# Order of the vector engine's work within one turn of the last feed-forward stage (ffn1)

A Trainium2 kernel in raw Bass, reviewed for correctness before it was run.

## The reference

~~~python
import numpy as np
import jax
import jax.numpy as jnp
def _softmax(x, axis=-1):
    return jax.nn.softmax(x, axis=axis)
def _gelu(x):
    return jax.nn.gelu(x, approximate=True)
def _silu(x):
    return jax.nn.silu(x)
def _sigmoid(x):
    return jax.nn.sigmoid(x)
def _layernorm(x, axis=-1, eps=1e-05):
    m = jnp.mean(x, axis=axis, keepdims=True)
    v = jnp.var(x, axis=axis, keepdims=True)
    return (x - m) / jnp.sqrt(v + eps)
def _scatter_add(tgt, idx, src, axis=0):
    return tgt.at[idx].add(src)
def _segment_sum(src, seg, n):
    return jax.ops.segment_sum(src, seg, n)
kernel_name = 'mk_seq_postln_d2_jaxref_r8_9afc93'
def setup_inputs(seed: int=0):
    np.random.seed(seed)
    _w = jnp.asarray
    def _L0_attn_setup():
        import jax, jax.numpy as jnp
        import numpy as np
        NUM_HEADS = 16
        HIDDEN = 256
        HEAD_DIM = HIDDEN // NUM_HEADS
        ROTARY_DIM = HEAD_DIM // 4
        ROPE_BASE = 10000.0
        def _rope_angles(seq_len, dtype=jnp.float32):
            inv_freq = 1.0 / ROPE_BASE ** (jnp.arange(0, ROTARY_DIM, 2, dtype=dtype) / ROTARY_DIM)
            t = jnp.arange(seq_len, dtype=dtype)
            freqs = jnp.einsum('s,d->sd', t, inv_freq)
            emb = jnp.concatenate([freqs, freqs], axis=-1)
            return (jnp.cos(emb), jnp.sin(emb))
        def _rotate_half(x):
            x1, x2 = jnp.split(x, 2, axis=-1)
            return jnp.concatenate([-x2, x1], axis=-1)
        key = jax.random.key(seed)
        k1, k2, k3 = jax.random.split(key, 3)
        B, S = (2, 256)
        scale_qkv = 1.0 / np.sqrt(HIDDEN)
        return {'hidden_states': jax.random.normal(k1, (B, S, HIDDEN), dtype=jnp.float32), 'w_qkv': jax.random.normal(k2, (HIDDEN, 3 * HIDDEN), dtype=jnp.float32) * scale_qkv, 'b_qkv': jnp.zeros((3 * HIDDEN,), dtype=jnp.float32), 'w_out': jax.random.normal(k3, (HIDDEN, HIDDEN), dtype=jnp.float32) * scale_qkv, 'b_out': jnp.zeros((HIDDEN,), dtype=jnp.float32)}
    _L0_attn_in = _L0_attn_setup()
    def _L0_ffn_setup():
        import jax, jax.numpy as jnp
        import numpy as np
        import math
        B, S, D = (2, 256, 256)
        P = 4
        PW = 2
        L = 2
        STD = 0.02
        EPS = 1e-05
        def _layer_norm(x, g, b):
            m = jnp.mean(x, axis=-1, keepdims=True)
            v = jnp.mean(jnp.square(x - m), axis=-1, keepdims=True)
            return (x - m) * jax.lax.rsqrt(v + EPS) * g + b
        key = jax.random.key(seed)
        ks = jax.random.split(key, 16)
        n = lambda k, shape: jax.random.normal(k, shape, dtype=jnp.float32) * STD
        inp = {'x': jax.random.normal(ks[0], (B, S, D), dtype=jnp.float32), 'amp_w': n(ks[1], (D, D)), 'amp_b': jnp.zeros((D,), jnp.float32), 'ph_w': n(ks[2], (D, D)), 'ph_b': jnp.zeros((D,), jnp.float32), 'ent_w': n(ks[3], (L, D, P * D)), 'ent_b': jnp.zeros((L, P * D), jnp.float32), 'ent_pw': n(ks[4], (L, P * D, D)), 'ent_pb': jnp.zeros((L, D), jnp.float32), 'path_w': n(ks[5], (L, PW, D, D)), 'path_b': jnp.zeros((L, PW, D), jnp.float32), 'phase': jax.random.normal(ks[6], (L, PW, D), dtype=jnp.float32), 'ln3_g': jnp.ones((L, D), jnp.float32), 'ln3_b': jnp.zeros((L, D), jnp.float32), 'ln4_g': jnp.ones((L, D), jnp.float32), 'ln4_b': jnp.zeros((L, D), jnp.float32)}
        return inp
    _L0_ffn_in = _L0_ffn_setup()
    def _L1_attn_setup():
        import jax, jax.numpy as jnp
        import numpy as np
        B, T, C, H = (4, 512, 256, 16)
        Dh = C // H
        def _feature_map(x):
            return jax.nn.elu(x) + 1.0
        key = jax.random.key(seed)
        ks = jax.random.split(key, 7)
        s = 0.02
        return {'x': jax.random.normal(ks[0], (B, T, C), dtype=jnp.float32), 'cos': jax.random.uniform(ks[1], (T, Dh), dtype=jnp.float32), 'sin': jax.random.uniform(ks[2], (T, Dh), dtype=jnp.float32), 'Wq': jax.random.normal(ks[3], (C, C), dtype=jnp.float32) * s, 'Wk': jax.random.normal(ks[4], (C, C), dtype=jnp.float32) * s, 'Wv': jax.random.normal(ks[5], (C, C), dtype=jnp.float32) * s, 'Wo': jax.random.normal(ks[6], (C, C), dtype=jnp.float32) * s}
    _L1_attn_in = _L1_attn_setup()
    def _L1_ffn_setup():
        import jax, jax.numpy as jnp
        import numpy as np
        N_BLOCKS = 6
        DIM = 256
        HIDDEN = 4 * DIM
        LN_EPS = 1e-05
        W_SCALE = 0.02
        def _block(x, w1, b1, w2, b2):
            h = jax.nn.gelu(jnp.einsum('bsd,hd->bsh', x, w1) + b1, approximate=False)
            return jnp.einsum('bsh,dh->bsd', h, w2) + b2 + x
        def _layernorm(x, g, b):
            mu = jnp.mean(x, axis=-1, keepdims=True)
            var = jnp.mean(jnp.square(x - mu), axis=-1, keepdims=True)
            return (x - mu) * jax.lax.rsqrt(var + LN_EPS) * g + b
        key = jax.random.key(seed)
        ks = jax.random.split(key, 4)
        x = jax.random.normal(ks[0], (4, 256, DIM), dtype=jnp.float32)
        W1 = jax.random.normal(ks[1], (N_BLOCKS, HIDDEN, DIM), dtype=jnp.float32) * W_SCALE
        B1 = jnp.zeros((N_BLOCKS, HIDDEN), dtype=jnp.float32)
        W2 = jax.random.normal(ks[2], (N_BLOCKS, DIM, HIDDEN), dtype=jnp.float32) * W_SCALE
        B2 = jnp.zeros((N_BLOCKS, DIM), dtype=jnp.float32)
        LN_G = jnp.ones((N_BLOCKS - 1, DIM), dtype=jnp.float32)
        LN_B = jnp.zeros((N_BLOCKS - 1, DIM), dtype=jnp.float32)
        return {'x': x, 'W1': W1, 'B1': B1, 'W2': W2, 'B2': B2, 'LN_G': LN_G, 'LN_B': LN_B}
    _L1_ffn_in = _L1_ffn_setup()
    _d = {'L0_attn_hidden_states': _L0_attn_in['hidden_states'], 'L0_attn_w_qkv': _L0_attn_in['w_qkv'], 'L0_attn_b_qkv': _L0_attn_in['b_qkv'], 'L0_attn_w_out': _L0_attn_in['w_out'], 'L0_attn_b_out': _L0_attn_in['b_out'], 'L0_ffn_amp_w': _L0_ffn_in['amp_w'], 'L0_ffn_amp_b': _L0_ffn_in['amp_b'], 'L0_ffn_ph_w': _L0_ffn_in['ph_w'], 'L0_ffn_ph_b': _L0_ffn_in['ph_b'], 'L0_ffn_ent_w': _L0_ffn_in['ent_w'], 'L0_ffn_ent_b': _L0_ffn_in['ent_b'], 'L0_ffn_ent_pw': _L0_ffn_in['ent_pw'], 'L0_ffn_ent_pb': _L0_ffn_in['ent_pb'], 'L0_ffn_path_w': _L0_ffn_in['path_w'], 'L0_ffn_path_b': _L0_ffn_in['path_b'], 'L0_ffn_phase': _L0_ffn_in['phase'], 'L0_ffn_ln3_g': _L0_ffn_in['ln3_g'], 'L0_ffn_ln3_b': _L0_ffn_in['ln3_b'], 'L0_ffn_ln4_g': _L0_ffn_in['ln4_g'], 'L0_ffn_ln4_b': _L0_ffn_in['ln4_b'], 'L1_attn_cos': _L1_attn_in['cos'], 'L1_attn_sin': _L1_attn_in['sin'], 'L1_attn_Wq': _L1_attn_in['Wq'], 'L1_attn_Wk': _L1_attn_in['Wk'], 'L1_attn_Wv': _L1_attn_in['Wv'], 'L1_attn_Wo': _L1_attn_in['Wo'], 'L1_ffn_W1': _L1_ffn_in['W1'], 'L1_ffn_B1': _L1_ffn_in['B1'], 'L1_ffn_W2': _L1_ffn_in['W2'], 'L1_ffn_B2': _L1_ffn_in['B2'], 'L1_ffn_LN_G': _L1_ffn_in['LN_G'], 'L1_ffn_LN_B': _L1_ffn_in['LN_B']}
    _x0 = _d['L0_attn_hidden_states']
    _d['L0_attn_hidden_states'] = jax.random.normal(jax.random.fold_in(jax.random.key(seed), 1), (4, 512, 256), dtype=_x0.dtype)
    del _x0
    return _d
def reference(L0_attn_hidden_states, L0_attn_w_qkv, L0_attn_b_qkv, L0_attn_w_out, L0_attn_b_out, L0_ffn_amp_w, L0_ffn_amp_b, L0_ffn_ph_w, L0_ffn_ph_b, L0_ffn_ent_w, L0_ffn_ent_b, L0_ffn_ent_pw, L0_ffn_ent_pb, L0_ffn_path_w, L0_ffn_path_b, L0_ffn_phase, L0_ffn_ln3_g, L0_ffn_ln3_b, L0_ffn_ln4_g, L0_ffn_ln4_b, L1_attn_cos, L1_attn_sin, L1_attn_Wq, L1_attn_Wk, L1_attn_Wv, L1_attn_Wo, L1_ffn_W1, L1_ffn_B1, L1_ffn_W2, L1_ffn_B2, L1_ffn_LN_G, L1_ffn_LN_B):
    def _L0_attn_ref(hidden_states, w_qkv, b_qkv, w_out, b_out):
        import jax, jax.numpy as jnp
        import numpy as np
        NUM_HEADS = 16
        HIDDEN = 256
        HEAD_DIM = HIDDEN // NUM_HEADS
        ROTARY_DIM = HEAD_DIM // 4
        ROPE_BASE = 10000.0
        def _rope_angles(seq_len, dtype=jnp.float32):
            inv_freq = 1.0 / ROPE_BASE ** (jnp.arange(0, ROTARY_DIM, 2, dtype=dtype) / ROTARY_DIM)
            t = jnp.arange(seq_len, dtype=dtype)
            freqs = jnp.einsum('s,d->sd', t, inv_freq)
            emb = jnp.concatenate([freqs, freqs], axis=-1)
            return (jnp.cos(emb), jnp.sin(emb))
        def _rotate_half(x):
            x1, x2 = jnp.split(x, 2, axis=-1)
            return jnp.concatenate([-x2, x1], axis=-1)
        B, S, H = hidden_states.shape
        qkv = jnp.einsum('bsh,hf->bsf', hidden_states, w_qkv) + b_qkv
        qkv = qkv.reshape(B, S, NUM_HEADS, 3 * HEAD_DIM)
        q = jnp.transpose(qkv[..., :HEAD_DIM], (0, 2, 1, 3))
        k = jnp.transpose(qkv[..., HEAD_DIM:2 * HEAD_DIM], (0, 2, 1, 3))
        v = jnp.transpose(qkv[..., 2 * HEAD_DIM:], (0, 2, 1, 3))
        cos, sin = _rope_angles(S, q.dtype)
        q_rot, q_pass = (q[..., :ROTARY_DIM], q[..., ROTARY_DIM:])
        k_rot, k_pass = (k[..., :ROTARY_DIM], k[..., ROTARY_DIM:])
        q_rot = q_rot * cos + _rotate_half(q_rot) * sin
        k_rot = k_rot * cos + _rotate_half(k_rot) * sin
        q = jnp.concatenate([q_rot, q_pass], axis=-1)
        k = jnp.concatenate([k_rot, k_pass], axis=-1)
        scores = jnp.einsum('bhqd,bhkd->bhqk', q, k)
        causal = jnp.tril(jnp.ones((S, S), dtype=bool))
        scores = jnp.where(causal, scores, jnp.float32(-jnp.inf).astype(scores.dtype))
        probs = jax.nn.softmax(scores, axis=-1)
        attn = jnp.einsum('bhqk,bhkd->bhqd', probs, v)
        attn = jnp.transpose(attn, (0, 2, 1, 3)).reshape(B, S, H)
        return jnp.einsum('bsh,hf->bsf', attn, w_out) + b_out
    def _L0_ffn_ref(x, amp_w, amp_b, ph_w, ph_b, ent_w, ent_b, ent_pw, ent_pb, path_w, path_b, phase, ln3_g, ln3_b, ln4_g, ln4_b):
        import jax, jax.numpy as jnp
        import numpy as np
        import math
        B, S, D = (2, 256, 256)
        P = 4
        PW = 2
        L = 2
        STD = 0.02
        EPS = 1e-05
        def _layer_norm(x, g, b):
            m = jnp.mean(x, axis=-1, keepdims=True)
            v = jnp.mean(jnp.square(x - m), axis=-1, keepdims=True)
            return (x - m) * jax.lax.rsqrt(v + EPS) * g + b
        amp = jax.nn.sigmoid(x @ amp_w + amp_b)
        ph = jnp.tanh(x @ ph_w + ph_b) * math.pi
        h = (jnp.cos(ph) + jnp.sin(ph)) * amp
        for l in range(L):
            e = h @ ent_w[l] + ent_b[l]
            ent = e @ ent_pw[l] + ent_pb[l]
            h = _layer_norm(h + ent, ln3_g[l], ln3_b[l])
            t = jnp.einsum('bsd,pdf->pbsf', h, path_w[l]) + path_b[l][:, None, None, :]
            mod = jnp.cos(phase[l]) + jnp.sin(phase[l])
            interf = jnp.sum(t * mod[:, None, None, :], axis=0)
            h = _layer_norm(h + interf, ln4_g[l], ln4_b[l])
        return h
    def _L1_attn_ref(x, cos, sin, Wq, Wk, Wv, Wo):
        import jax, jax.numpy as jnp
        import numpy as np
        B, T, C, H = (4, 512, 256, 16)
        Dh = C // H
        def _feature_map(x):
            return jax.nn.elu(x) + 1.0
        b, t, c = x.shape
        h, dh = (H, c // H)
        def proj(W):
            y = jnp.einsum('btc,oc->bto', x, W)
            return y.reshape(b, t, h, dh).transpose(0, 2, 1, 3)
        q = _feature_map(proj(Wq))
        k = _feature_map(proj(Wk))
        v = proj(Wv)
        kv = jnp.einsum('bhtd,bhte->bhde', k, v)
        z = 1.0 / (jnp.einsum('bhtd,bhd->bht', q, k.sum(axis=2)) + 1e-06)
        out = jnp.einsum('bhtd,bhde,bht->bhte', q, kv, z)
        out = out.transpose(0, 2, 1, 3).reshape(b, t, c)
        return jnp.einsum('btc,oc->bto', out, Wo)
    def _L1_ffn_ref(x, W1, B1, W2, B2, LN_G, LN_B):
        import jax, jax.numpy as jnp
        import numpy as np
        N_BLOCKS = 6
        DIM = 256
        HIDDEN = 4 * DIM
        LN_EPS = 1e-05
        W_SCALE = 0.02
        def _block(x, w1, b1, w2, b2):
            h = jax.nn.gelu(jnp.einsum('bsd,hd->bsh', x, w1) + b1, approximate=False)
            return jnp.einsum('bsh,dh->bsd', h, w2) + b2 + x
        def _layernorm(x, g, b):
            mu = jnp.mean(x, axis=-1, keepdims=True)
            var = jnp.mean(jnp.square(x - mu), axis=-1, keepdims=True)
            return (x - mu) * jax.lax.rsqrt(var + LN_EPS) * g + b
        for i in range(N_BLOCKS):
            x = _block(x, W1[i], B1[i], W2[i], B2[i])
            if i < N_BLOCKS - 1:
                x = _layernorm(x, LN_G[i], LN_B[i])
        return x
    x = L0_attn_hidden_states
    x = _layernorm(x + _L0_attn_ref(x, L0_attn_w_qkv, L0_attn_b_qkv, L0_attn_w_out, L0_attn_b_out), axis=-1)
    x = _layernorm(x + _L0_ffn_ref(x, L0_ffn_amp_w, L0_ffn_amp_b, L0_ffn_ph_w, L0_ffn_ph_b, L0_ffn_ent_w, L0_ffn_ent_b, L0_ffn_ent_pw, L0_ffn_ent_pb, L0_ffn_path_w, L0_ffn_path_b, L0_ffn_phase, L0_ffn_ln3_g, L0_ffn_ln3_b, L0_ffn_ln4_g, L0_ffn_ln4_b), axis=-1)
    x = _layernorm(x + _L1_attn_ref(x, L1_attn_cos, L1_attn_sin, L1_attn_Wq, L1_attn_Wk, L1_attn_Wv, L1_attn_Wo), axis=-1)
    x = _layernorm(x + _L1_ffn_ref(x, L1_ffn_W1, L1_ffn_B1, L1_ffn_W2, L1_ffn_B2, L1_ffn_LN_G, L1_ffn_LN_B), axis=-1)
    return x
_drawn_inputs = setup_inputs
def setup_inputs(seed=0):
    import zlib
    import numpy as np
    out = dict(_drawn_inputs(seed))
    spreads = {'L0_attn_b_qkv': (0.0, 0.1),
     'L0_attn_b_out': (0.0, 0.1),
     'L0_ffn_amp_b': (0.0, 0.1),
     'L0_ffn_ph_b': (0.0, 0.1),
     'L0_ffn_ent_b': (0.0, 0.1),
     'L0_ffn_ent_pb': (0.0, 0.1),
     'L0_ffn_path_b': (0.0, 0.1),
     'L0_ffn_ln3_g': (1.0, 0.2),
     'L0_ffn_ln3_b': (0.0, 0.1),
     'L0_ffn_ln4_g': (1.0, 0.2),
     'L0_ffn_ln4_b': (0.0, 0.1),
     'L1_ffn_B1': (0.0, 0.1),
     'L1_ffn_B2': (0.0, 0.1),
     'L1_ffn_LN_G': (1.0, 0.2),
     'L1_ffn_LN_B': (0.0, 0.1)}
    factors = {}
    for name, (base, spread) in spreads.items():
        noise = np.random.default_rng([zlib.crc32(name.encode()), seed]).standard_normal(out[name].shape)
        drawn = base * np.exp(spread * noise) if base else spread * noise
        out[name] = jnp.asarray(drawn.astype(out[name].dtype))
    for name, factor in factors.items():
        out[name] = (out[name] * factor).astype(out[name].dtype)
    return out
~~~

## The kernel before

This version passed the check below.

Parts that the change does not touch are left out, as marked.

~~~python
from contextlib import ExitStack
import numpy as np
import concourse.bass as bass
from concourse import mybir
ALU = mybir.AluOpType
ACT = mybir.ActivationFunctionType
F32 = mybir.dt.float32
F32R = mybir.dt.float32r
I32 = mybir.dt.int32
P = 128
B, S, D = 4, 512, 256
RT = S // P
KC = D // P
NT = B * RT
H, DH = 16, 16
PAIRS = H // 2
SLOT = 64
STAGES = 4
M0 = 1024
MC0 = M0 // P
BLOCKS = 6
HID = 1024
FC = HID // P
EPS = 1e-5
MASKED = -1e30
ROUND_MAGIC = 1.5 * 2.0 ** 23
TWO_PI = (6.28125, float(np.float32(2 * np.pi - 6.28125)),
          float(2 * np.pi - 6.28125 - np.float64(np.float32(2 * np.pi - 6.28125))))
PI_F32 = float(np.float32(np.pi))
G_COL = 4 + 2 * MC0 + BLOCKS * FC
B_COL = G_COL + (BLOCKS - 1) * KC
BIAS_COLS = B_COL + (BLOCKS - 1) * KC
STAGE_ORDER = (1, 3, 0, 2)
# ... lines 34 to 49 left out
RSTD_STEPS = 11
RSQRT_MAGIC = 0x5F1FFFF9
STEP_2 = (0.703952253, 2.38924456)
STEP_3 = 0.375
VAR_FACTOR = 1.0 / (STEP_2[0] * STEP_3) ** 2
# ... lines 55 to 109 left out
def sb(stack, nc, name, shape, dt=F32):
    return stack.enter_context(nc.sbuf_tensor(name, shape, dt))
def sems(stack, nc, names):
    return {n: stack.enter_context(nc.semaphore(n)) for n in names.split()}
def build(nc, A, out):
    g = Shared()
    top = ExitStack()
    with top:
        g.ps = top.enter_context(nc.psum_tensor("ps", [P, 8, 512], F32))
# ... lines 119 to 141 left out
        g.x3_dram = nc.dram_tensor("x3_kept", (B, S, D), F32, kind="Internal").ap()
# ... lines 143 to 165 left out
def prep(nc, A, g):
    ps, ident, pre = g.ps, g.ident, g.pre
    stack = ExitStack()
    with stack:
# ... lines 170 to 271 left out
        def _(v):
# ... lines 273 to 303 left out
            for n in range(STAGES):
# ... lines 305 to 318 left out
                else:
                    l = n - 2
                    if l == 0:
                        for k, ((high, low), lo) in enumerate(L1_SPLIT):
                            v.wait_ge(s["a_h"], 1 + k + 1)
                            v.tensor_tensor(low[:, :, lo:lo + D], raw_l1[:, k, :, :], high[:, :, lo:lo + D].bitcast(F32),
                                            ALU.subtract).then_inc(s["v_l"], 1)
                    v.wait_ge(s["p_prod"], l + 1)
# ... lines 327 to 344 left out
J_ORDER = (0, 3, 1, 2)
UNIT_AT = ((0, 0, "project", 0), (0, 2, "project", 1), (0, 3, "stack", 0), (1, 0, "project", 2),
           (1, 1, "stack", 1), (1, 2, "project", 3), (1, 3, "stack", 2), (2, 1, "stack", 3))
VALUES_AT = {(1, 0): (0, 1), (1, 1): (2,), (1, 3): (3,)}
PREVIOUS = ((2, 2, "att_T", 0), (2, 3, "att_T", 1), (3, 2, "out", 0), (3, 3, "out", 1),
            (6, 2, "next_T", 0), (6, 3, "next_T", 1))
AHEAD = ((3, 0, "x_T", 0), (3, 1, "x_T", 1))
def work_table(when):
    rows = [(p, r, kind, (1, t)) for p, r, kind, t in UNIT_AT]
    if when != "last":
        rows += [(p + 4, r, kind, (0, t)) for p, r, kind, t in UNIT_AT] + list(AHEAD)
    if when != "first":
        rows += PREVIOUS
    return {(p, r): (kind, arg) for p, r, kind, arg in sorted(rows, key=lambda row: row[:2])}
def exchange_list(when):
    table, uses = work_table(when), []
    for p in range(PAIRS):
        for r in range(RT):
# ... lines 363 to 365 left out
            if kind == "stack":
                uses.append((kind, arg))
            if r == 2 and p % 2 and (p > 1 or when != "first"):
                uses.append(("group", (p - 3) // 2))
    return uses
class Uses:
    def __init__(self, before, per_entry, after):
        self.before, self.after = before, after
        self.lists = {when: per_entry(when) for when in ("first", "loop", "last")}
    def number(self, i, when, key):
        if when == "before":
            return self.before.index(key) + 1
        if when == "first":
            return len(self.before) + self.lists["first"].index(key) + 1
        start = len(self.before) + len(self.lists["first"])
        if when == "after":
            return start + (B - 2) * len(self.lists["loop"]) + len(self.lists["last"]) + self.after.index(key) + 1
        return (i - 1) * len(self.lists["loop"]) + start + self.lists[when].index(key) + 1
WORK = Uses([("x_T", 0), ("x_T", 1)] + [(kind, (0, t)) for _, _, kind, t in UNIT_AT],
            lambda when: list(work_table(when).values()), [row[2:] for row in PREVIOUS])
EXCHANGE = Uses([("stack", (0, t)) for t in range(RT)] + [("neg", 0)], exchange_list, [("group", -1)])
def attention0(nc, A, g):
    ps, ident, ident_r, xn = g.ps, g.ident, g.ident_r, g.xn
    x_in, x_res = g.hs[:, 0, :, :], g.hs[:, 1, :, :]
    GROUPS = H // 4
    UH = H // 2
    UC = 3 * D // 2
    UP = UH // 2
    COLS = [S - P * i for i in range(RT)]
    OFF = [sum(COLS[:i]) for i in range(RT)]
    stack = ExitStack()
    with stack:
# ... lines 398 to 434 left out
        def entries(eng, entry):
            entry(0, "first")
            with eng.Fori(1, B - 1) as i:
                entry(i, "loop")
# ... lines 439 to 445 left out
        def _(sp):
# ... lines 447 to 467 left out
            def entry(i, when):
# ... lines 469 to 471 left out
                for p in range(PAIRS):
                    if p < PAIRS - 1 or when != "last":
                        max_row(i, when, p + 1)
                    if p == 4 and when != "first":
                        sp.wait_ge(s["v_work"], WORK.number(i, when, ("out", 1)) + 1)
                        sp.dma_start(x_res, x_dram[:, i, :, :]).then_inc(s["xres_in"], 16)
# ... lines 478 to 480 left out
        def _(pool):
# ... lines 482 to 517 left out
            def entry(i, when):
# ... lines 519 to 521 left out
                for p in range(PAIRS):
                    for r in range(RT):
# ... lines 524 to 528 left out
                        if (p % UP, r) in VALUES_AT and (u or when != "last"):
# ... lines 530 to 532 left out
                            for t in VALUES_AT[p % UP, r]:
                                values(i, u, t)
                        if when != "first" and (p, r) == (PAIRS - 1, 0):
                            keep(i - 1)
                        if when != "first" and (p, r) == (PAIRS - 1, 2):
                            residual_bias(i)
                if when == "loop":
# ... lines 540 to 547 left out
        def _(act):
# ... lines 549 to 587 left out
            def entry(i, when):
                table = work_table(when)
                before = (None, None)
                for p in range(PAIRS):
                    for r in range(RT):
                        exponentials(i, p, r)
                        if r == RT - 1 and p % 2 == 0 and (p or when != "first"):
                            copy_outputs(i, when, p // 2 - 1, ("neg", p + 1))
                        kind, arg = table.get((p, r), (None, None))
# ... lines 597 to 614 left out
        def _(pe):
# ... lines 616 to 702 left out
            def entry(i, when):
                table = work_table(when)
                for p in range(PAIRS):
                    for r in range(RT):
# ... lines 707 to 712 left out
                        if p and p % 2 == 0:
                            value_pass(i, p // 2 - 1, r)
                        elif p == 0 and when != "first":
                            value_pass(i - 1, GROUPS - 1, r)
                        score_pass(i, p, r)
                        if (p, r) in table:
                            use_work(i, when, *table[p, r])
                        if r == 2 and p % 2 and (p > 1 or when != "first"):
                            transpose_outputs(i, when, (p - 3) // 2)
            use_work(-1, "before", "x_T", 0)
# ... lines 723 to 740 left out
        def _(v):
# ... lines 742 to 771 left out
            def take_outputs(i, when, q):
# ... lines 773 to 777 left out
                v.tensor_tensor(
                    att[:, :, 4 * q * DH:4 * (q + 1) * DH].rearrange("p t (h d) -> p t h d", h=4),
                    o[:, :, :, 0:DH], bcast(inv[:, :, :], 3, [P, RT, 4, DH]), ALU.mult).then_inc(s["ex_read"], 1)
            def low(i, when, kind, c):
                b = i + 1 if kind == "x_T" else i - 1
                v.wait_ge(s[{"x_T": "a_xT", "att_T": "a_attT", "next_T": "a_nT"}[kind]], KC * b + c + 1)
# ... lines 784 to 821 left out
            def entry(i, when):
# ... lines 823 to 828 left out
                for n, (p, r) in enumerate(slots):
# ... lines 830 to 837 left out
                    if kind in ("x_T", "att_T", "next_T"):
                        low(i, when, kind, arg)
                    kind, arg = table.get(slots[n - 2], (None, None)) if n >= 2 else (None, None)
                    if kind == "project":
                        stack_low(i, *arg)
                    kind, arg = table.get((p, r), (None, None))
                    if kind in ("project", "stack", "out"):
                        take_work(i, when, kind, arg)
                    if r == 2 and p % 2 and (p > 1 or when != "first"):
                        take_outputs(i, when, (p - 3) // 2)
                    if r == RT - 1:
                        if p + 2 < PAIRS:
                            negate(i, p + 2)
                        elif when != "last":
                            negate(i + 1, p + 2 - PAIRS)
                    if (p, r) == (4, 0) and when != "first":
                        norm = normalise(i, when)
                    next(norm, None)
# ... lines 856 to 859 left out
            for c in range(KC):
                low(-1, "before", "x_T", c)
            v.wait_ge(s["wsplit_h"], 1)
            v.tensor_tensor(wqkv_l[:, :, :], raw_qkv, wqkv_h[:, :, :].bitcast(F32),
# ... lines 864 to 879 left out
            for c in range(KC):
                low(B, "after", "att_T", c)
            for half in range(2):
                take_work(B, "after", "out", half)
            for _ in normalise(B, "after"):
                pass
            for c in range(KC):
                low(B, "after", "next_T", c)
            chain.settle()
def wave_ffn(nc, A, g):
    ps, ident, xn, hs = g.ps, g.ident, g.xn, g.hs
    LAST = STAGES - 1
    stack = ExitStack()
    with stack:
# ... lines 894 to 905 left out
        TURN = ((0, (0, 3)), (1, (1, 0)), (2, (1, 1)), (3, (1, 2)))
# ... lines 907 to 1041 left out
        def _(v):
# ... lines 1043 to 1060 left out
            def moments(st, b):
# ... lines 1062 to 1065 left out
                statistics(banks(b), b % 2, s["v_scale"])
            def low(st, b):
                for c in range(KC):
                    v.wait_ge(s["a_th"], st * 2 * B + 2 * b + c + 1)
# ... lines 1070 to 1073 left out
            with v.Fori(0, LAST) as st:
                chain.enter(st, RSTD_STEPS * B)
                for b, (later, done) in TURN:
                    low(st, b)
                    moments(st + later, done)
            chain.leave(LAST)
# ... lines 1080 to 1082 left out
            for b in range(B):
# ... lines 1084 to 1092 left out
                if b >= 2:
                    low(LAST, b - 2)
            low(LAST, B - 2)
            low(LAST, B - 1)
def attention1(nc, A, g):
    ps, ident, hs = g.ps, g.ident, g.hs
    UNITS = KC + RT
    NUM = P + P // DH
# ... lines 1101 to 1342 left out
def ffn1(nc, A, g, out):
    ps, ident, xn, hs = g.ps, g.ident, g.xn, g.hs
    LAST = BLOCKS - 1
    HB = B * FC
    stack = ExitStack()
    with stack:
# ... lines 1349 to 1415 left out
        def _(pe):
# ... lines 1417 to 1419 left out
                    pe.wait_ge(s["v_x3"], 1)
                else:
                    src, at = xn[:, b % 2, :, :], KC * turn_of(i, b)
                    pe.wait_ge(s["v_norm"], turn_of(i, b))
                    pe.wait_ge(s["a_T"], at)
                for c in range(KC):
                    if i is not None:
                        pe.wait_ge(s["v_T"], at - KC + c + 1)
                    for t in range(RT):
                        mm = pe.transpose(ps[:, 6 + c, t * P:(t + 1) * P], src[:, t, c * P:(c + 1) * P], ident[:, :])
                    mm.then_inc(s["p_T"], 1)
            def hidden(i, b):
                for f in range(FC):
                    n = b * FC + f
                    if f == 0:
                        if not isinstance(i, int) or i or b == B - 1:
                            pe.wait_ge(s["v_T"], KC * (turn_of(i, b) - B + 1))
                    if b == 0 and f % 2 == 0 and (not isinstance(i, int) or i):
                        pe.wait_ge(s["v_w"], i * 8 - 4 + f // 2 + 1)
                    if not isinstance(i, int) or i * HB + n >= 4:
                        pe.wait_ge(s["a_g"], i * HB + n - 3)
                    k = 0
                    for c in range(KC):
                        for w, x in ((w1_h, g.xT_h), (w1_h, g.xT_l), (w1_l, g.xT_h)):
                            mm = pe.matmul(ps[:, n % 4, :], w[:, c, f * P:(f + 1) * P], x[:, b, c, :],
                                           start=(k == 0), stop=(k == 5))
                            k += 1
                    mm.then_inc(s["p_hid"], 1)
            def output(i, b):
                pe.wait_ge(s["v_gl"], i * HB + (b + 1) * FC)
                if b == 0:
                    pe.wait_ge(s["v_w"], i * 8 + 4)
                if not isinstance(i, int) or i or b:
                    pe.wait_ge(s["v_sum"], turn_of(i, b) - 1)
                for t in range(RT):
                    k = 0
                    for f in range(FC):
                        for x, w in ((G_h, w2_h), (G_h, w2_l), (G_l, w2_h)):
                            mm = pe.matmul(ps[:, 4 + t // 2, (t % 2) * D:(t % 2 + 1) * D],
                                           x[:, b % 2, f, t * P:(t + 1) * P], w[:, f, :],
                                           start=(k == 0), stop=(k == 3 * FC - 1))
                            k += 1
                mm.then_inc(s["p_out"], 1)
            def turn(i, when):
                hidden(i, 0)
                if when != "first":
                    output(i - 1, 3)
                    transposes(i - 1, 2)
                hidden(i, 1)
                output(i, 0)
                transposes(i - 1 if when != "first" else None, 3)
                hidden(i, 2)
                output(i, 1)
                hidden(i, 3)
                if when != "last":
                    transposes(i, 0)
                output(i, 2)
                if when != "last":
                    transposes(i, 1)
            turn(0, "first")
            with pe.Fori(1, LAST) as i:
                turn(i, "loop")
            turn(LAST, "last")
            output(LAST, 3)
        @block.scalar
        def _(act):
            def weight_high(i, w):
                if w == 0:
                    act.wait_ge(w2_in, (i + 2) * 16)
                    if not isinstance(i, int) or i:
                        act.wait_ge(s["p_out"], i * B)
                elif w == 4:
                    act.wait_ge(w1_in, (i + 3) * 16)
                act.activation(weight_piece(w, w1_h, w2_h), weight_piece(w, g.w1_raw, g.w2_raw), ACT.Copy
                               ).then_inc(s["a_w"], 1)
            def high(i, b):
                for c in range(KC):
                    if i is None:
                        act.wait_ge(s["p_T"], c + 1)
                        act.activation(g.xT_h[:, b, c, :], ps[:, 6 + c, :], ACT.Copy).then_inc(s["a_T"], 1)
                        continue
                    at = KC * turn_of(i, b)
                    gain = g.bias_col[:, bass.ds(G_COL + i * KC + c, 1)]
                    offset = g.bias_col[:, bass.ds(B_COL + i * KC + c, 1)]
                    act.wait_ge(s["p_T"], at + c + 1)
                    act.wait_ge(s["v_T"], at - KC + c + 1)
                    act.sem_inc(g.carrier["a_carrier"], 1)
                    act.activation(xT32[:, c, :], ps[:, 6 + c, :], ACT.Identity, bias=offset, scale=gain)
                    act.activation(g.xT_h[:, b, c, :], ps[:, 6 + c, :], ACT.Identity, bias=offset, scale=gain
                                   ).then_inc(s["a_T"], 1)
            def gelu(i, b, f):
                n = b * FC + f
                bias = g.bias_col[:, bass.ds(4 + 2 * MC0 + i * FC + f, 1)]
                act.wait_ge(s["p_hid"], i * HB + n + 1)
                if not isinstance(i, int) or i * HB + n >= 4:
                    act.wait_ge(s["v_gl"], i * HB + n - 3)
                if f == 0 and (not isinstance(i, int) or turn_of(i, b) > 2):
                    act.wait_ge(s["p_out"], turn_of(i, b) - 2)
                act.sem_inc(g.carrier["a_carrier"], 1)
                act.activation(G32[:, n % 4, :], ps[:, n % 4, :], ACT.Gelu, bias=bias)
                act.activation(G_h[:, b % 2, f, :], ps[:, n % 4, :], ACT.Gelu, bias=bias).then_inc(s["a_g"], 1)
            def turn(i, when):
                for f in range(FC):
                    gelu(i, 0, f)
                if when != "first":
                    high(i - 1, 1)
                for f in range(FC):
                    if f < 4:
                        weight_high(i, f)
                    gelu(i, 1, f)
                if when != "first":
                    high(i - 1, 2)
                for f in range(FC):
                    gelu(i, 2, f)
                high(i - 1 if when != "first" else None, 3)
                for f in range(FC):
                    gelu(i, 3, f)
                    if f % 2 and when != "last":
                        weight_high(i, 4 + f // 2)
                if when != "last":
                    high(i, 0)
            turn(0, "first")
            with act.Fori(1, LAST) as i:
                turn(i, "loop")
            turn(LAST, "last")
        @block.vector
        def _(v):
            chain = Chain(v, s["v_chain"])
            def weight_low(i, w):
                v.wait_ge(s["a_w"], i * 8 + w + 1)
                v.tensor_tensor(weight_piece(w, w1_l, w2_l), weight_piece(w, g.w1_raw, g.w2_raw),
                                weight_piece(w, w1_h, w2_h).bitcast(F32), ALU.subtract).then_inc(s["v_w"], 1)
            def low(i, b):
                for c in range(KC):
                    if i is None:
                        v.wait_ge(s["a_T"], c + 1)
                        src = ps[:, 6 + c, :]
                    else:
                        v.wait_ge(s["a_T"], KC * turn_of(i, b) + c + 1)
                        src = xT32[:, c, :]
                    v.tensor_tensor(g.xT_l[:, b, c, :], src, g.xT_h[:, b, c, :].bitcast(F32),
                                    ALU.subtract).then_inc(s["v_T"], 1)
            def gelu_low(i, b, f):
                n = b * FC + f
                v.wait_ge(s["a_g"], i * HB + n + 1)
                v.tensor_tensor(G_l[:, b % 2, f, :], G32[:, n % 4, :], G_h[:, b % 2, f, :].bitcast(F32),
                                ALU.subtract).then_inc(s["v_gl"], 1)
            def residual(i, b):
                v.wait_ge(s["p_out"], turn_of(i, b))
                if not isinstance(i, int) or i or b == B - 1:
                    v.wait_ge(s["g_res"], turn_of(i, b) - B + 1)
                if not isinstance(i, int) or i or b:
                    v.wait_ge(s["v_norm"], turn_of(i, b) - 1)
                v.tensor_tensor(g.rsum[:, :, :], ps[:, 4:6, :].rearrange("p a (b c) -> p (a b) c", c=D),
                                g.x_a[:, b * RT:(b + 1) * RT, :], ALU.add).then_inc(s["v_sum"], 1)
            def norm(i, b, last):
                v.wait_ge(s["v_sum"], turn_of(i, b))
                if last:
                    v.wait_ge(s[f"x3_in{b // 2}"], 16)
                    kept = (g.w1_raw[:, :, :].rearrange("p a (b d) -> p (a b) d", d=D) if b < 2 else
                            g.w2_raw[:, :, :])
                    chain.step(v.tensor_tensor(g.rsum[:, :, :], g.rsum[:, :, :],
                                               kept[:, b % 2 * RT:(b % 2 + 1) * RT, :], ALU.add))
                    chain.settle()
                steps = rstd_steps(v, chain, g.lnw, [g.rsum[:, k, :] for k in range(RT)], g.lnw["y"][:, :])
                for _ in steps:
                    yield
                chain.settle()
                if last and b >= 2:
                    v.wait_ge(s[f"y_out{b % 2}"], 16)
                elif not isinstance(i, int) or turn_of(i, b) > 2:
                    v.wait_ge(s["p_T"], KC * (turn_of(i, b) - 1))
                    v.wait_ge(s["g_mul"], turn_of(i, b) - 2)
                for k in range(RT):
                    ins = v.tensor_scalar(xn[:, b % 2, k, :], g.rsum[:, k, :], g.lnw["mv"][:, k, 0:1],
                                          g.lnw["y"][:, k:k + 1], ALU.subtract, ALU.mult)
                ins.then_inc(s["v_norm"], 1)
            def gelu_lows(i, b, steps, pieces=()):
                for f in range(FC):
                    gelu_low(i, b, f)
                    for at, w in pieces:
                        if at == f:
                            weight_low(i, w)
                    next(steps, None)
                    next(steps, None)
                for _ in steps:
                    pass
            def turn(i, when):
                last = when == "last"
                if when != "first":
                    residual(i - 1, 2)
                gelu_lows(i, 0, norm(i - 1, 2, False) if when != "first" else iter(()))
                if when != "first":
                    low(i - 1, 1)
                    residual(i - 1, 3)
                gelu_lows(i, 1, norm(i - 1, 3, False) if when != "first" else iter(()),
                          [(f, f) for f in range(4)])
                if when != "first":
                    low(i - 1, 2)
                residual(i, 0)
                gelu_lows(i, 2, norm(i, 0, last))
                residual(i, 1)
                low(i - 1 if when != "first" else None, 3)
                gelu_lows(i, 3, norm(i, 1, last), [] if last else [(2 * k + 1, 4 + k) for k in range(4)])
                if not last:
                    low(i, 0)
            layernorm(v, chain, g.lnw, g.rsum, x3_last, s["v_x3"])
            v.wait_ge(s["v_x3"], 1)
            turn(0, "first")
            with v.Fori(1, LAST) as i:
                chain.enter(i - 1, RSTD_STEPS * B)
                turn(i, "loop")
            chain.leave(LAST - 1)
            turn(LAST, "last")
            for b in (2, 3):
                residual(LAST, b)
                for _ in norm(LAST, b, True):
                    pass
TRANSPOSED = ("L0_ffn_ent_w", "L1_attn_Wq", "L1_attn_Wk", "L1_attn_Wv", "L1_attn_Wo", "L1_ffn_W1", "L1_ffn_W2")
UNUSED = ("L1_attn_cos", "L1_attn_sin")
def laid_out(inputs):
    arrays = {}
    for name, value in inputs.items():
        if name in TRANSPOSED:
            arrays[name + "_T"] = np.ascontiguousarray(np.swapaxes(np.asarray(value), -1, -2))
        elif name not in UNUSED:
            arrays[name] = np.ascontiguousarray(value)
    return {**arrays, **shape_constants()}
def shape_constants():
    q = np.arange(P)
    kmask = np.where(q[:, None] > q[None, :], np.float32(MASKED), np.float32(0))
    qmask = np.zeros((P, S), np.float32)
    qmask[:, S - P:] = kmask.T
    inv_freq = (np.float32(1.0) / np.float32(10000.0) ** (np.arange(0, 4, 2, dtype=np.float32) / np.float32(4)))
    angle = np.arange(S, dtype=np.float32)[:, None] * inv_freq[None, :].astype(np.float32)
    angle = np.concatenate([angle, angle], axis=1)
    sign = np.array([-1, -1, 1, 1], np.float32)
    rope = np.stack([np.cos(angle), np.sin(angle) * sign]).astype(np.float32)
    rope = rope.reshape(2, RT, P, 4).transpose(2, 0, 1, 3)
    heads = (q[:, None] // DH == q[None, :] // DH).astype(np.float32)
    column = (q[:, None] // DH == np.arange(P // DH)[None, :]).astype(np.float32)
    return {"c_ident": np.eye(P, dtype=np.float32), "c_kmask": kmask, "c_qmask": qmask,
            "c_rope": np.ascontiguousarray(rope), "c_blocks": np.concatenate([heads, column], axis=1)}
def kernel(**inputs):
    import concourse.bacc as bacc
    from concourse.bass_utils import run_bass_kernel_spmd
    nc = bacc.Bacc("TRN2", target_bir_lowering=False, num_devices=1)
    arrays = laid_out(inputs)
    A = {name: nc.dram_tensor(name, a.shape, mybir.dt.from_np(a.dtype), kind="ExternalInput").ap()
         for name, a in arrays.items()}
    out = nc.dram_tensor("out", (B, S, D), F32, kind="ExternalOutput").ap()
    build(nc, A, out)
    result = run_bass_kernel_spmd(nc, [arrays], core_ids=[0])
    return result.results[0]["out"]
~~~

## The change

The change moves the low-half split of batch 3's transposed input ahead of the GELU low halves of batch 2 in the vector engine's `turn`. The tensor engine makes that transpose before `hidden(i, 2)`, so the split can be taken early. `xT_l` for batch 3 is then ready well before `hidden(i, 3)` needs it, and `residual(i, 1)` is followed directly by the last group of GELU low halves.

~~~diff
--- before.py
+++ after.py
@@ -1616,11 +1616,11 @@
                           [(f, f) for f in range(4)])
                 if when != "first":
                     low(i - 1, 2)
                 residual(i, 0)
+                low(i - 1 if when != "first" else None, 3)
                 gelu_lows(i, 2, norm(i, 0, last))
                 residual(i, 1)
-                low(i - 1 if when != "first" else None, 3)
                 gelu_lows(i, 3, norm(i, 1, last), [] if last else [(2 * k + 1, 4 + k) for k in range(4)])
                 if not last:
                     low(i, 0)
             layernorm(v, chain, g.lnw, g.rsum, x3_last, s["v_x3"])
~~~

## The check

The check is the build for the chip, then a run in the instruction-level simulator with its race detector on. The run must end, and the outputs must be finite and agree with the reference within bounds. The ways it can end:

A. it passes
B. a data race: two accesses to the same memory (SBUF, PSUM or DRAM) that nothing orders, a PSUM bank conflict among them
C. a semaphore race: a wait that different increments can meet, or an increment or clear that is not ordered with a wait and can change what the wait sees
D. deadlock or hang: instructions wait on each other for ever, whether the build finds the cycle, the simulator stops, or the run times out
E. NaN or inf turns up in an output or on the way
F. wrong values: finite, but they differ from the reference by more than the check allows
G. a read of memory that was never written or still holds another tile's data, or an access out of bounds
H. the build refuses the kernel: no space, an operand or instruction that the hardware rules do not allow, or a check of the builder such as low-precision accumulation
I. the chip stops the program with an error

## The review, before the run

Only the vector engine's program order changes. No wait value, buffer or instruction is altered, so the risk lies in whether the new order fits the fixed orders on ScalarE and TensorE.

**Who feeds the moved call.** `low(None, 3)` in the first turn waits `v.wait_ge(s["a_T"], c + 1)`. Later turns wait for `KC * turn_of(i, b) + c + 1`. The visible increments of `a_T` are both in ScalarE's `high`. ScalarE's turn runs `gelu(i, 2, f)` for all eight `f`, and only then `high(i - 1 if when != "first" else None, 3)`. So the moved call cannot finish until ScalarE has passed `gelu(i, 2, 7)`.

**What those GELUs need.** `gelu` waits `act.wait_ge(s["v_gl"], i * HB + n - 3)`, because `G32[:, n % 4, :]` is a ring of four. `v_gl` rises by one per `gelu_low`, which is on the vector engine.

**First turn, i = 0, HB = 32, FC = 8:**
- VectorE finishes `gelu_lows(0, 0)` and `gelu_lows(0, 1)`, so `v_gl` = 16. It does `residual(0, 0)`, which needs `p_out` >= 1, and then enters `low(None, 3)`, waiting for `a_T` >= 1. `a_T` is still 0.
- ScalarE does `gelu(0, 2, 0..3)`, n = 16 to 19, which need `v_gl` of 13 to 16. All are met.
- `gelu(0, 2, 4)` has n = 20 and needs `v_gl` >= 17. The 17th increment is `gelu_low(0, 2, 0)`, now placed behind `low(None, 3)`.
- ScalarE waits on VectorE for `v_gl` = 17. VectorE waits on ScalarE for `a_T` = 1.

Neither engine's program can skip ahead. In the old order `gelu_lows(i, 2, ...)` came first and released the ring. `low` followed, when ScalarE could already reach `high`.

**Can another engine break the cycle?** TensorE has done `transposes(None, 3)`, so `p_T` is satisfied. It can issue all of `hidden(0, 2)`: n = 23 needs `a_g` >= 20, which `gelu(0, 2, 3)` supplies. `output(0, 1)` needs `v_gl` >= 16 and `v_sum` >= 1, both met. `hidden(0, 3)` then waits `v_T` >= KC * (4 - 4 + 1) = 2, which only the stuck `low` raises. TensorE stops too. Nothing shown on GpSimd or the DMA queues increments `v_gl` or `a_T`.

**Loop turns** would have the same cycle: `v_gl` stands at 32i + 16, ScalarE needs 32i + 17, and `high(i - 1, 3)` comes after it. The first turn is reached before any of them.

**Checked and found safe:**
- `ps[:, 6 + c, :]` is written by the transposes, read by `high` after `p_T` and read by `low` after `a_T`. The order is unchanged.
- `xT32` is rewritten only after `v_T` reaches `at - KC + c + 1`. The sequence of `low` calls is the same, so the counts agree.
- `xT_l[:, 3]` is still rewritten only behind `high`, whose transposes follow the previous `hidden(i - 1, 3)` on TensorE.
- `G_h[:, b % 2]` reuse at `gelu(0, 2, 0)` needs `p_out` >= 1. `output(0, 0)` provides it once `v_gl` >= 8 and `v_w` >= 4, both of which come earlier.
- `residual(0, 0)` keeps its place before the moved call, so `v_sum` still reaches 1.
- Totals of `v_T`, `v_gl`, `v_sum` and `v_norm` per turn are unchanged. Operands, shapes and numerics are untouched, and the build has no new rule to refuse.

The place that deserves the least trust is the moved `low(..., 3)` ahead of `gelu_lows(i, 2, ...)`, set against ScalarE's order `gelu(i, 2, *)` then `high(..., 3)`. The four-deep `G32` ring cannot cover eight GELUs.

Chances: A 2%, B 1%, C 1%, D 94%, E 0.5%, F 0.5%, G 0.5%, H 0.3%, I 0.2%.

Forecast: D

## The result

The version deadlocked.

~~~text
DeadlockException: Deadlock detected!
simulate(): machine quiescent with 12 timeline(s) still parked — deadlock:
  core 0 I-10604: parked on SemWait { wait: SyncWait { sync_type: semaphore, id: 211, ant_name: Some("v_gl"), wait_mode: sem_ge_imm, wait_value: Some(17), wait_reg: None }, receive_overhead_ns: 4 }
  core 0 I-11415: parked on SemWait { wait: SyncWait { sync_type: semaphore, id: 205, ant_name: Some("a_T"), wait_mode: sem_ge_imm, wait_value: Some(1), wait_reg: None }, receive_overhead_ns: 7 }
  core 0 I-11417: parked on DeviceAcquire { device: Engine { engine: DVE, component: WAIT_STAGE }, role: OTHER, parts: DeviceParts { mask: 65535, mode: 0 } }
  core 0 I-11419: parked on DeviceAcquire { device: Engine { engine: DVE, component: WAIT_STAGE }, role: OTHER, parts: DeviceParts { mask: 65535, mode: 0 } }
  core 0 I-11421: parked on DeviceAcquire { device: Engine { engine: DVE, component: WAIT_STAGE }, role: OTHER, parts: DeviceParts { mask: 65535, mode: 0 } }
  core 0 I-11422: parked on DeviceAcquire { device: Engine { engine: DVE, component: WAIT_STAGE }, role: OTHER, parts: DeviceParts { mask: 65535, mode: 0 } }
  core 0 I-11423: parked on DeviceAcquire { device: Engine { engine: DVE, component: WAIT_STAGE }, role: OTHER, parts: DeviceParts { mask: 65535, mode: 0 } }
  core 0 I-11424: parked on DeviceAcquire { device: Engine { engine: DVE, component: WAIT_STAGE }, role: OTHER, parts: DeviceParts { mask: 65535, mode: 0 } }
  core 0 I-11426: parked on DeviceAcquire { device: Engine { engine: DVE, component: WAIT_STAGE }, role: OTHER, parts: DeviceParts { mask: 65535, mode: 0 } }
  core 0 I-12541: parked on SemWait { wait: SyncWait { sync_type: semaphore, id: 208, ant_name: Some("v_w"), wait_mode: sem_ge_reg, wait_value: None, wait_reg: Some("SP_tmp_8319") }, receive_overhead_ns: 0 }
  core 0 I-8364: parked on SemWait { wait: SyncWait { sync_type: semaphore, id: 215, ant_name: Some("v_norm"), wait_mode: sem_ge_reg, wait_value: None, wait_reg: Some("Pool_tmp_8361") }, receive_overhead_ns: 8 }
  core 0 I-8775: parked on SemWait { wait: SyncWait { sync_type: semaphore, id: 206, ant_name: Some("v_T"), wait_mode: sem_ge_imm, wait_value: Some(2), wait_reg: None }, receive_overhead_ns: 12 }
  Core 0: DVE waits for ACT, ACT waits for DVE.
  The program has branches, so an instruction said to be still to come may never run.
[cut]
~~~

## The repair

A later version passed the same check. Against the failing version:

~~~diff
--- before.py
+++ after.py
@@ -1611,20 +1611,20 @@
                 gelu_lows(i, 0, norm(i - 1, 2, False) if when != "first" else iter(()))
                 if when != "first":
                     low(i - 1, 1)
                     residual(i - 1, 3)
                 gelu_lows(i, 1, norm(i - 1, 3, False) if when != "first" else iter(()),
                           [(f, f) for f in range(4)])
                 if when != "first":
                     low(i - 1, 2)
                 residual(i, 0)
+                gelu_lows(i, 2, norm(i, 0, last))
                 low(i - 1 if when != "first" else None, 3)
-                gelu_lows(i, 2, norm(i, 0, last))
                 residual(i, 1)
                 gelu_lows(i, 3, norm(i, 1, last), [] if last else [(2 * k + 1, 4 + k) for k in range(4)])
                 if not last:
                     low(i, 0)
             layernorm(v, chain, g.lnw, g.rsum, x3_last, s["v_x3"])
             v.wait_ge(s["v_x3"], 1)
             turn(0, "first")
             with v.Fori(1, LAST) as i:
                 chain.enter(i - 1, RSTD_STEPS * B)
~~~

## Why

The fault is the place of one call in VectorE's `turn`: `low(i - 1 if when != "first" else None, 3)` stood before `gelu_lows(i, 2, norm(i, 0, last))`. ScalarE has the opposite order. Its `turn` runs all eight `gelu(i, 2, f)` and only then `high(i - 1 if when != "first" else None, 3)`.

Two semaphores tie these orders together. `high` raises `a_T`, which `low` waits for. `gelu_low` raises `v_gl`, which `gelu` waits for because `G32[:, n % 4, :]` has four slots.

In the first turn, i = 0, FC = 8 and HB = 32:

- VectorE finishes `gelu_lows` for batches 0 and 1, so `v_gl` is 16. After `residual(0, 0)` it enters `low(None, 3)`, whose first wait is `v.wait_ge(s["a_T"], c + 1)` with c = 0. It needs 1.
- ScalarE runs `gelu(0, 2, 0)` to `gelu(0, 2, 3)`, n = 16 to 19. Their waits `i * HB + n - 3` are 13 to 16, all met.
- `gelu(0, 2, 4)` has n = 20 and needs `v_gl` of 17.

The 17th increment is `gelu_low(0, 2, 0)`. In VectorE's code it comes after `low(None, 3)`. The first increment of `a_T` is in `high(None, 3)`, which in ScalarE's code comes after `gelu(0, 2, 4)`. So VectorE, parked in `low`, waits for ScalarE, and ScalarE, parked in `gelu`, waits for VectorE.

The tool shows these two waits: `v_gl` with `wait_value: Some(17)` and `a_T` with `wait_value: Some(1)`. It sums up "DVE waits for ACT, ACT waits for DVE".

The other entries fit as followers. The seven parked on DVE's `WAIT_STAGE` stand behind the stopped VectorE instruction. `v_T` at 2 matches TensorE's wait in `hidden(0, 3)`, `KC * (turn_of(i, b) - B + 1)`. The waits on `v_w` and `v_norm` sit in registers of SP and Pool; both semaphores are raised by VectorE, but the waiting code is left out.

The repair puts `gelu_lows(i, 2, norm(i, 0, last))` back ahead of `low(..., 3)`. `gelu_low(0, 2, 0)` needs `a_g` of 17, which `gelu(0, 2, 0)` has already given. It raises `v_gl` to 17 and frees `gelu(0, 2, 4)`. The two engines then go round the ring until n = 23, ScalarE reaches `high(None, 3)`, and `low` follows. This removes the cycle itself; no wait or check is weakened.

The repair does not restore the whole old order. `low(..., 3)` now precedes `residual(i, 1)`, where the version before the change had it after. That version and the repaired one both passed, so the order of `low` and `residual(i, 1)` has nothing to do with the deadlock. What closed the cycle is `low` standing ahead of `gelu_lows(i, 2, ...)`.

In a loop turn the numbers have the same shape: `v_gl` stands at 32i + 16 and `gelu(i, 2, 4)` needs 32i + 17, with `high(i - 1, 3)` after it. The failing run stopped in the first turn, so that part was not run. The body of `turn_of` is left out; its values here are read from the waits that use it.

## On a chip

It would hang on a chip too: both waits are real semaphore waits in the two engines' own programs, and the Trainium skill's "TensorE: Matmul & The Clock Gate" says the ScalarE and VectorE queues are strictly in order, so neither could pass its stopped instruction. The Trainium skill's "Debugging Trainium Hangs" counts an unsatisfiable set of semaphore waits among the usual causes of a hang, which ends as an execute timeout. No chip run is shown.

## The review in hindsight

The review was right, in both cause and letter. The deciding step was setting the moved call against the other engine's fixed order: "ScalarE's turn runs `gelu(i, 2, f)` for all eight `f`, and only then `high(i - 1 if when != "first" else None, 3)`."

It then put numbers on the ring. It named n = 20 needing `v_gl` >= 17 and `low` waiting for `a_T` = 1, and the tool printed those same two values. It also asked whether a third engine could break the cycle and found TensorE stopping in `hidden(0, 3)` at `v_T` >= 2, another value that the tool printed.

It used values of `turn_of`, whose body is left out, without saying that they were inferred. The waits that use it allowed the inference, and the printed `v_T` value agrees.

## What to carry to other kernels

When a call is moved earlier on one engine, list the semaphores it waits for, find the engine that raises them, and read what that engine must finish first in its own order. If that work goes through a ring of N slots which the moved call's engine drains, count how many items come before the awaited increment: here eight GELUs stood before `high` and the ring had four slots. Work the waits out with numbers for the first trip; a move that changes no wait value can still close a cycle.
